# A change to a kernel

A Trainium2 kernel in Tile for eight cores. Each change is traced through the code before it is run; then its result is given, and at the end why.

## The inputs

From the reference program:

~~~python
kernel_name = 'mk_cond_seq_d2_seqx_r2_fd05ed'
~~~

The reference program's inputs, by name, type and shape, before any split over the cores:

~~~text
x: bfloat16 [2, 2048, 512]
cond_1024: bfloat16 [2, 512]
L0_cond_Wm: bfloat16 [512, 3072]
L0_cond_bm: bfloat16 [3072]
L0_cond_Lam_re: bfloat16 [128]
L0_cond_Lam_im: bfloat16 [128]
L0_cond_B_re: bfloat16 [128, 512]
L0_cond_B_im: bfloat16 [128, 512]
L0_cond_C_re: bfloat16 [512, 128]
L0_cond_C_im: bfloat16 [512, 128]
L0_cond_D_diag: bfloat16 [512]
L0_cond_log_step: bfloat16 [128]
L0_cond_Wc: bfloat16 [512, 1024]
L0_cond_bc: bfloat16 [1024]
L0_cond_W1: bfloat16 [512, 2048]
L0_cond_b1: bfloat16 [2048]
L0_cond_W2: bfloat16 [2048, 512]
L0_cond_b2: bfloat16 [512]
L1_cond_ln_g: bfloat16 [512]
L1_cond_ln_b: bfloat16 [512]
L1_cond_Wg: bfloat16 [512, 512]
L1_cond_bg: bfloat16 [512]
L1_cond_Wb: bfloat16 [512, 512]
L1_cond_bb: bfloat16 [512]
L1_cond_Wqkv: bfloat16 [1536, 512]
L1_cond_bqkv: bfloat16 [1536]
L1_cond_Wp: bfloat16 [512, 512]
L1_cond_bp: bfloat16 [512]
L1_cond_W1: bfloat16 [2048, 512]
L1_cond_b1: bfloat16 [2048]
L1_cond_W2: bfloat16 [512, 2048]
L1_cond_b2: bfloat16 [512]
~~~

## The kernel

This version passes the check below. Parts that the changes do not touch are left out, as marked.

~~~python
import contextlib
import math
import concourse.bass as bass
from concourse import mybir
from concourse.kernels.custom_comms.operand import DstId, remote_transfer
from concourse.libnrt import PhysicalAddress, get_dma_mask_from_physical, logical_to_physical_core_id
from concourse.masks import make_identity
ACT = mybir.ActivationFunctionType
ALU = mybir.AluOpType
F32 = mybir.dt.float32
BF = mybir.dt.bfloat16
ds = bass.ds
W8 = ("core_a", "core_b", "hbm")
W4 = ("core_b", "hbm")
GROUPS = [list(range(8))]
MAGIC = 12582912.0
EXP_SHIFT = -40.0
HK = 2080
def input_shard_spec():
    return {
        "x": ("core_a", W4, None),
        "L0_cond_Wm": (None, W8),
        "L0_cond_bm": (W8,),
        "L0_cond_Wc": (None, W8),
        "L0_cond_bc": (W8,),
        "L1_cond_Wg": (W4, None),
        "L1_cond_Wb": (W4, None),
        "L1_cond_bg": (W4,),
        "L1_cond_bb": (W4,),
    }
def chip_core(arm, rank):
    base = arm.logical - arm.logical % 8
    return logical_to_physical_core_id(base + rank, arm.node_id_4, trn_type="TRN2")
def dst_id(phys):
    pa = PhysicalAddress.from_phys(phys)
    return DstId(rid=pa.rid, pnc=pa.pnc)
def kernel(tc, ins, outs):
    nc = tc.nc
    V, S, G, T, SY = nc.vector, nc.scalar, nc.gpsimd, nc.tensor, nc.sync
# ... lines 40 to 42 left out
    def P(name, shape, dt=F32):
        return per.tile(shape, dt, name=name)
    ident = P("ident", [128, 128], BF)
    yy = P("yy", [128, 4, 512])
    qT = P("qT", [128, 4, 512], BF)
    kv = P("kv", [128, 2, HK], BF)
    kvr = P("kvr", [128, 2, 3, HK], BF)
    oall = P("oall", [128, 8, 512], BF)
    odram = nc.dram_tensor("odram", [3, 8, 128, 512], BF)
    WpT = P("WpT", [128, 4, 512], BF)
    Grow = P("Grow", [128, 512])
    Srow = P("Srow", [128, 512])
    Brow = P("Brow", [128, 512])
    gff = P("gff", [128, 512])
    W2 = P("W2", [128, 16, 512], BF)
    WT = P("WT", [128, 3, 4, 512], BF)
    h3 = P("h3", [128, 4, 512], BF)
    nr = P("nr", [128, 4, 512], BF)
    cols = P("cols", [128, 64])
    rws = P("rws", [128, 16])
    rwb = P("rwb", [128, 16], BF)
    rowT = P("rowT", [16, 128], BF)
    bpT = P("bpT", [4, 128], BF)
# ... lines 66 to 88 left out
    W1 = w1p.tile([128, 4, 2048], BF, name="W1")
# ... lines 90 to 96 left out
    def Q(name, shape, dt=F32):
        return sp.tile(shape, dt, name=name)
    def mmt():
        return pmm.tile([128, 512], F32, name="mm", tag="mm")
    def trt():
        return ptr.tile([128, 1024], BF, name="tr", tag="tr")
# ... lines 103 to 122 left out
    cc = glob.enter_context(tc.collective(
        replica_groups=GROUPS, shared_outs=[cg[:], gall[:], zall[:], kvr[:], oall[:], odram[:, :, :, :]], sems=13))
    man = contextlib.ExitStack()
    man.enter_context(tc.manual_schedule())
    def bcast(slot, dst, src):
        inc = cc.remote_dma_broadcast_einops(dst[:], src[:], remote_sem=cc.sems[slot], repeat="R p f -> S p R f")
        cc.wait_inc(cc.sems[slot], inc, acquire=[dst[:]])
    def vec_rows(nm):
        return ins[nm][:].rearrange("(t p) -> t p", p=128)
# ... lines 132 to 135 left out
        G.dma_start(out=rowsL[i:i + 1, :], in_=vec_rows(nm))
    make_identity(nc, ident[:])
    G.iota(ioa[:, 0:512], pattern=[[1, 512]], base=0, channel_multiplier=0, allow_small_or_imprecise_dtypes=True)
    def ld_x(t):
        SY.dma_start(out=x_sb[:, t, :], in_=ins["x"][0, 128 * t:128 * t + 128, :])
# ... lines 141 to 156 left out
    for i, (v_, m_) in enumerate(((1.0, 1.0), (512.0, 1.0), (1024.0, 513.0), (1536.0, 1025.0))):
# ... lines 158 to 161 left out
    def ln_stats(src):
        st = wk.tile([128, 6], F32, name="st", tag="st")
        mv = wk.tile([128, 2], F32, name="mv", tag="mv")
        V.bn_stats(st[:], src)
        V.bn_aggr(mv[:], st[:])
        V.tensor_scalar(mv[:, 1:2], mv[:, 1:2], 1e-5, None, op0=ALU.add)
        return mv
    def ln_rstd(mv):
        rs = wk.tile([128, 1], F32, name="rs", tag="rs")
        G.tensor_tensor(rs[:], mv[:, 1:2], mhalf[:], op=ALU.pow)
        return rs
    def ln_norm(dst, src, mv, rs):
        V.tensor_scalar(dst, src, mv[:, 0:1], rs, op0=ALU.subtract, op1=ALU.mult)
    def ln_apply(src, dst):
        mv = ln_stats(src)
        ln_norm(dst, src, mv, ln_rstd(mv)[:])
    def evac_scaled(dst, src, scale, shift, on_act):
        if on_act and shift is None:
            S.activation(dst, src, ACT.Copy, scale=scale)
        elif on_act:
            S.activation(dst, src, ACT.Identity, scale=scale, bias=shift)
        elif shift is None:
            V.tensor_scalar(dst, src, scale, None, op0=ALU.mult)
        else:
            V.tensor_scalar(dst, src, scale, shift, op0=ALU.mult, op1=ALU.add)
    def ln_norm_act(dst, src, mv, rs):
        nm = wk.tile([128, 1], F32, name="nm", tag="nm")
        G.tensor_scalar(nm[:], mv[:, 0:1], rs, -1.0, op0=ALU.mult, op1=ALU.mult)
        S.activation(dst, src, ACT.Identity, scale=rs, bias=nm[:])
    def ln_stats2(s0, s1):
        st = [wk.tile([128, 6], F32, name="st", tag="st") for _ in range(2)]
        mv = wk.tile([128, 2, 2], F32, name="mv2", tag="mv2")
        V.bn_stats(st[0][:], s0)
        V.bn_stats(st[1][:], s1)
        for i in range(2):
            V.bn_aggr(mv[:, i, :], st[i][:])
        V.tensor_scalar(mv[:, :, 1], mv[:, :, 1], 1e-5, None, op0=ALU.add)
        return mv
    def ln_rstd2(mv):
        rs = wk.tile([128, 2], F32, name="rs2", tag="rs2")
        G.tensor_tensor(rs[:], mv[:, :, 1], mhalf[:].to_broadcast([128, 2]), op=ALU.pow)
        return [(mv[:, i, :], rs[:, i:i + 1]) for i in range(2)]
    def half_T_mm(hf, tiles):
        for t in range(2):
            for d in range(4):
                T.transpose(tiles[d // 2][:, 256 * (d % 2) + 128 * t:256 * (d % 2) + 128 * t + 128],
                            nr[:, 2 * hf + t, 128 * d:128 * d + 128], ident[:])
    def half_T(hf, tiles, dst, scale, shift, act=(0, 1)):
        half_T_mm(hf, tiles)
        for d in (0, 2, 1, 3):
            evac_scaled(dst[:, d, 256 * hf:256 * hf + 256], tiles[d // 2][:, 256 * (d % 2):256 * (d % 2) + 256], scale[:, d:d + 1],
                        None if shift is None else shift[:, d:d + 1], act[d // 2])
    def warm(n):
        wt = mmt()
        for _ in range(n):
            T.matmul(wt[:], ident[:], wsrc, start=True, stop=True)
    colC = Q("colC", [128, 4])
    colL = Q("colL", [128, 3])
# ... lines 220 to 230 left out
    BT = Q("BT", [128, 2, 4, 128], BF)
    zz = Q("zz", [128, 2, 512], BF)
    th = zz[:].rearrange("p a b -> p (a b)").bitcast(F32)
    pm = mmt()
    tTv = tT[:].rearrange("p (b t) -> p t b", b=2)
    def cond_mm(j):
        for t in range(4):
            w = Wm[:, t, 128 * j:128 * j + 128] if j < 3 else Wc[:, t, :]
            T.matmul(pm[:, 2 * j:2 * j + 2], w, tTv[:, t, :], start=(t == 0), stop=(t == 3), skip_group_check=True)
    pa = trt()
    T.transpose(pa[:, 0:8], rowsC[:], ident[0:8, 0:8])
    V.tensor_copy(tT[:], pa[:, 0:8])
    st1 = [wk.tile([128, 6], F32, name="st", tag="st") for _ in range(4)]
    mv1 = [wk.tile([128, 2, 2], F32, name="mv2", tag="mv2") for _ in range(2)]
    def ln1_aggr(k):
        for i in range(2):
            V.bn_aggr(mv1[k][:, i, :], st1[2 * k + i][:])
        V.tensor_scalar(mv1[k][:, :, 1], mv1[k][:, :, 1], 1e-5, None, op0=ALU.add)
    V.bn_stats(st1[0][:], x_sb[:, 0, :])
    pM = trt()
    T.transpose(pM[:, 0:4], rowsM[:], ident[0:4, 0:4])
    for j in range(4):
        cond_mm(j)
    pL = mmt()[:].bitcast(BF)
    T.transpose(pL[:, 0:3], rowsL[:], ident[0:3, 0:3])
    V.tensor_copy(colC[:], pM[:, 0:4])
    V.tensor_tensor(cgs[:].rearrange("p (j b) -> p j b", b=2), pm[:, 0:8].rearrange("p (j b) -> p j b", b=2),
                    colC[:].unsqueeze(2).to_broadcast([128, 4, 2]), op=ALU.add)
    bcast(0, cg, cgs)
    G.memset(Cc[:, :, :, 0:1], 0.0)
    G.memset(rowsB[:, 0:1], 0.0)
    for i, nm in enumerate(("L0_cond_C_re", "L0_cond_C_im")):
        SY.dma_start(out=Cc[:, i, :, :], in_=ins[nm][:, :].rearrange("(t p) c -> p t c", p=128))
    offB = {}
# ... lines 265 to 275 left out
    for i in range(2):
        V.bn_aggr(mv1[0][:, i, :], st1[i][:])
    V.tensor_scalar(sm[:, 4:5], tu, MAGIC, MAGIC, op0=ALU.add, op1=ALU.subtract)
    V.tensor_scalar(mv1[0][:, :, 1], mv1[0][:, :, 1], 1e-5, None, op0=ALU.add)
    V.tensor_tensor(tu, tu, sm[:, 4:5], op=ALU.subtract)
    V.tensor_tensor(a_, lre, dt_, op=ALU.mult)
    n01 = ln_rstd2(mv1[0])
# ... lines 283 to 293 left out
    def ln1_T(t):
        for d in range(4):
            T.transpose(pu_t[d // 2][:, 512 * (d % 2) + 128 * t:512 * (d % 2) + 128 * t + 128], nr[:, t, 128 * d:128 * d + 128], ident[:])
    V.tensor_scalar(ph[:, 0:512], th, MAGIC, MAGIC, op0=ALU.add, op1=ALU.subtract)
    V.tensor_tensor(ph[:, 0:512], th, ph[:, 0:512], op=ALU.subtract)
    ln_norm_act(nr[:, 3, :], x_sb[:, 3, :], *n23[1])
    ln_norm(nr[:, 2, :], x_sb[:, 2, :], *n23[0])
# ... lines 301 to 303 left out
    G.tensor_scalar(phs[:], phv[:], MAGIC, None, op0=ALU.add)
    G.tensor_scalar(phs[:], phs[:], MAGIC, None, op0=ALU.subtract)
    G.tensor_tensor(ph[:, 512:516], phv[:], phs[:], op=ALU.subtract)
    warm(6)
    pB = mmt()[:].bitcast(BF)
    for i, Bm in enumerate((Bre, Bim)):
        for d in range(4):
            T.transpose(pB[:, 512 * i + 128 * d:512 * i + 128 * d + 128], Bm[:, 128 * d:128 * d + 128], ident[:])
    ln1_T(0)
    ln1_T(1)
# ... lines 314 to 318 left out
    nc.scalar.preload_act_table_set("trig_and_small")
    pb = mmt()[:].bitcast(BF)
    T.transpose(pb[:, 0:nB], rowsB[0:nB, :], ident[0:nB, 0:nB])
    warm(2)
    def bcol(nm, n):
        return colB[:, offB[nm]:offB[nm] + n]
# ... lines 325 to 345 left out
    for i in range(2):
        pu = mmt()
        for d in range(4):
            T.matmul(pu[:], BT[:, i, d, :], uT[:, d, :], start=(d == 0), stop=(d == 3))
# ... lines 350 to 353 left out
    for d in range(4):
        V.tensor_scalar(Gdg[:, d, :], ident[:], mflat[:, 8 + d:9 + d], None, op0=ALU.mult)
    V.tensor_tensor(Dg, bcol("L0_cond_D_diag", 4), mflat[:, 8:12], op=ALU.mult)
    for d in range(4):
        V.tensor_scalar(Ddg[:, d, :], ident[:], Dg[:, d:d + 1], None, op0=ALU.mult)
    pC = [mmt(), mmt()]
    for i in range(2):
        for d in range(4):
            T.matmul(pC[i][:, 128 * d:128 * d + 128], Cc[:, i, d, :], Gdg[:, d, :], start=True, stop=True, skip_group_check=True)
    nr_, ni_, den = sm[:, 8:9], sm[:, 9:10], sm[:, 5:6]
    c2r, c2i, c2in, c2rn = sm[:, 16:17], sm[:, 17:18], sm[:, 18:19], sm[:, 19:20]
# ... lines 365 to 375 left out
    G.tensor_tensor(sm[:, 15:16], ni_, lre, op=ALU.mult)
    G.tensor_tensor(sm[:, 15:16], sm[:, 14:15], sm[:, 15:16], op=ALU.subtract)
    G.tensor_tensor(c2r, sm[:, 13:14], sm[:, 11:12], op=ALU.mult)
    G.tensor_tensor(c2in, sm[:, 15:16], sm[:, 11:12], op=ALU.mult)
# ... lines 380 to 395 left out
    for j in range(3):
        n = 3 - j
        st0 = (1 + j) * 4
        for Tb, mu in ((TabA, muA), (TabB, muB)):
            G.tensor_copy(Tb[:, st0:st0 + 5 * (n - 1) + 1:5, :], mu[:, 1 + j:2 + j, :].to_broadcast([128, n, 2]))
    Cg = Q("Cg", [128, 2, 512], BF)
    G.tensor_tensor(Cg[:, 0, :], Ctm[:, 0, :], Ctm[:, 1, :], op=ALU.add)
    def tmp(k):
        return tw.tile([128, 512], BF, name="tmp" + k, tag="tmp" + k)
    vv = Q("vv", [128, 2, 512], BF)
    zend = Q("zend", [128, 2])
    rb = rr.to_broadcast([128, 512])
    tA, tB, tC, tD = tmp("a"), tmp("b"), tmp("a"), tmp("b")
    V.tensor_tensor(tA[:], Ub[:, 0, :], cosT, op=ALU.mult)
# ... lines 410 to 412 left out
    V.tensor_tensor(vv[:, 0, :], tA[:], tB[:], op=ALU.add)
    V.tensor_tensor(vv[:, 1, :], tD[:], tC[:], op=ALU.subtract)
    for i in range(2):
        V.tensor_tensor_scan(zz[:, i, :], rb, vv[:, i, :], 0.0, op0=ALU.mult, op1=ALU.add)
# ... lines 417 to 425 left out
    G.tensor_tensor(Aff, Aff, t1, op=ALU.mult)
    G.tensor_tensor(Bff, ccol[:, 4:8], t1, op=ALU.mult)
    G.tensor_tensor(Bff, Bff, mflat[:, 12:16], op=ALU.add)
    G.tensor_copy(ones[:], ident[0:16, 0:16].unsqueeze(2).to_broadcast([16, 16, 128]))
    xs = Q("xs", [128, 2, 512], BF)
    tA, tB, tC, tD = tmp("a"), tmp("b"), tmp("a"), tmp("b")
    V.tensor_tensor(tA[:], zz[:, 0, :], cosT, op=ALU.mult)
    V.tensor_tensor(tB[:], zz[:, 1, :], sinT, op=ALU.mult)
    V.tensor_tensor(Cg[:, 1, :], Ctm[:, 2, :], Ctm[:, 3, :], op=ALU.add)
    V.tensor_tensor(xs[:, 0, :], tA[:], tB[:], op=ALU.subtract)
    V.tensor_tensor(tC[:], zz[:, 0, :], sinT, op=ALU.mult)
    V.tensor_tensor(tD[:], zz[:, 1, :], cosT, op=ALU.mult)
    V.tensor_tensor(xs[:, 1, :], tC[:], tD[:], op=ALU.add)
    WTv = WT[:].rearrange("p c d n -> p (c d n)")
    WpTv = WpT[:].rearrange("p d n -> p (d n)")
    def wtrans(k, pw):
        for m in range(8):
            idx = 8 * k + m
            c, d, g = idx // 16, (idx // 4) % 4, idx % 4
            T.transpose(pw[:, 128 * m:128 * m + 128], Wq[:, c, g, 128 * d:128 * d + 128], ident[:])
    def wptrans(k, pw):
        for m in range(8):
            idx = 8 * k + m
            d, o = idx // 4, idx % 4
            T.transpose(pw[:, 128 * m:128 * m + 128], Wp[:, o, 128 * d:128 * d + 128], ident[:])
    def wt_out(k, pw):
        if k < 6:
            S.activation(WTv[:, 1024 * k:1024 * k + 1024], pw, ACT.Copy)
        else:
            S.activation(WpTv[:, 1024 * (k - 6):1024 * (k - 6) + 1024], pw, ACT.Copy, scale=1.0 / math.sqrt(512.0))
    def wt_do(k, pw):
        (wtrans if k < 6 else wptrans)(k % 6, pw)
        wt_out(k, pw)
    pys = [mmt() for _ in range(4)]
    for t in range(4):
        tt = slice(128 * t, 128 * t + 128)
        T.matmul(pys[t][:], ident[:], x_sb[:, t, :], start=True, stop=False, skip_group_check=True)
        for d in range(4):
            T.matmul(pys[t][:, 128 * d:128 * d + 128], uT[:, d, tt], Ddg[:, d, :], start=False, stop=False, skip_group_check=True)
    for k in (2, 3):
        wt_do(k, trt()[:])
    for k in (0, 1):
        wt_do(k, mmt()[:].bitcast(BF))
    for k in (4, 5):
        wt_do(k, trt()[:])
    for i in range(2):
        for t in range(4):
            T.matmul(pys[t][:], xs[:, i, 128 * t:128 * t + 128], Cg[:, i, :], start=False, stop=False, skip_group_check=True)
        wt_do(6 + i, mmt()[:].bitcast(BF))
    warm_to = trt()[:].bitcast(F32)
    for _ in range(3):
        T.matmul(warm_to, ident[:], wsrc, start=True, stop=True)
    nc.scalar.preload_act_table_set("gelu_apprx_tanh_and_others")
    Xi = Q("Xi", [128, 3])
    jk = Q("jk", [128, 8])
    zo = zall[:, ds(vb_i * 4, 4), :]
    for i, Tb in enumerate((TabA, TabB)):
        V.scalar_tensor_tensor(jk[:].rearrange("p (s t) -> p s t", t=2), Tb[:, ds(vc_i * 4, 4), :], 1.0, zo, op0=ALU.mult, op1=ALU.mult, accum_out=Xi[:, i:i + 1])
    V.tensor_scalar(Xi[:, 2:3], Xi[:, 1:2], -1.0, None, op0=ALU.mult)
    CX = Q("CX", [128, 2, 512], BF)
# ... lines 486 to 494 left out
    for t in range(4):
        SY.dma_start(out=W1[:, :, 512 * t:512 * t + 512], in_=ins["L0_cond_W1"][:, 512 * t:512 * t + 512].rearrange("(d p) c -> p d c", p=128))
        if t == 1:
            SY.dma_start(out=Wg[:], in_=ins["L1_cond_Wg"][:, :])
            SY.dma_start(out=Wb[:], in_=ins["L1_cond_Wb"][:, :])
            SY.dma_start(out=cbc[:], in_=ins["cond_1024"][:, :].partition_broadcast(128))
            SY.dma_start(out=b2row[:], in_=ins["L0_cond_b2"][:].unsqueeze(0))
            SY.dma_start(out=bqkv[:], in_=ins["L1_cond_bqkv"][:].rearrange("(g p c) -> p g c", p=128, c=3))
    for t in range(4):
        SY.dma_start(out=W2[:, 4 * t:4 * t + 4, :], in_=ins["L0_cond_W2"][512 * t:512 * t + 512, :].rearrange("(t p) c -> p t c", p=128))
    for t in range(4):
        for i, Tx in enumerate((Tre, Tim)):
            T.matmul(pys[t][:], Tx[:, 128 * t:128 * t + 128], CX[:, i, :], start=False, stop=(i == 1), skip_group_check=True)
    warm(8)
    nT = hTn = None
    hp_pool = []
    def ln2(hf):
        t0, t1_ = 2 * hf, 2 * hf + 1
        m0 = ln_stats(pys[t0][:])
        r0_ = ln_rstd(m0)
        m1 = ln_stats(pys[t1_][:])
        r1_ = ln_rstd(m1)
        ln_norm_act(nr[:, t0, :], pys[t0][:], m0, r0_[:])
        ln_norm(nr[:, t1_, :], pys[t1_][:], m1, r1_[:])
    nT = x_sb
    ln2(0)
    half_T(0, (trt(), trt()), nT, Aff, Bff)
    for t in range(2):
        S.activation(yy[:, t, :], pys[t][:], ACT.Copy)
    ln2(1)
    gb = Q("gb", [128, 2])
    junk = tmp("a")
    ownc = cbc[:, ds(vb_i, 1), :].rearrange("p o n -> p (o n)")
    V.scalar_tensor_tensor(junk[:], Wg[:], 1.0, ownc, op0=ALU.mult, op1=ALU.mult, accum_out=gb[:, 0:1])
    V.scalar_tensor_tensor(junk[:], Wb[:], 1.0, ownc, op0=ALU.mult, op1=ALU.mult, accum_out=gb[:, 1:2])
    V.tensor_tensor(gb[:], gb[:], colB[:, 0:2], op=ALU.add)
    bcast(2, gall, gb)
    V.tensor_copy(bqc[:], bqkv[:])
    def bc_row(dst, base, rt_):
        pr = mmt()
        for d in range(4):
            T.matmul(pr[:, 128 * d:128 * d + 128], ones[0:rt_.shape[0], base + d, :], rt_[:], start=True, stop=True, skip_group_check=True)
        V.tensor_copy(dst[:], pr[:])
    def rows_a():
        V.tensor_copy(gam[:], gall[:, ds(vb_i * 4, 4), :])
        gcol, btcol = gam[:, :, 0], gam[:, :, 1]
        V.tensor_tensor(rws[:, 4:8], gcol, bcol("L1_cond_ln_g", 4), op=ALU.mult)
        V.tensor_tensor(t1, gcol, bcol("L1_cond_ln_b", 4), op=ALU.mult)
        V.tensor_tensor(rws[:, 8:12], t1, btcol, op=ALU.add)
        V.tensor_copy(rws[:, 0:4], mflat[:, 20:24])
        V.memset(rws[:, 12:16], 0.0)
        V.tensor_copy(rwb[:], rws[:])
        V.tensor_copy(shb[:], rws[:, 8:12])
        prow = mmt()[:].bitcast(BF)
        T.transpose(prow[0:16, 0:128], rwb[:], ident[:])
        V.tensor_copy(rowT[:], prow[0:16, 0:128])
    def rows_b1():
        psb = mmt()
        for i, c in enumerate((0, 2)):
            for g in range(4):
                for d in range(4):
                    T.matmul(psb[:, 4 * i + g:4 * i + g + 1], WT[:, c, d, 128 * g:128 * g + 128], shb[:, d:d + 1], start=(d == 0), stop=(d == 3), skip_group_check=True)
        V.tensor_tensor(qb[:], psb[:, 0:4], bqc[:, :, 0], op=ALU.add)
        V.tensor_tensor(vbc[:], psb[:, 4:8], bqc[:, :, 2], op=ALU.add)
    def rows_b2():
        psb2 = mmt()
        for o in range(4):
            for d in range(4):
                T.matmul(psb2[:, o:o + 1], WpT[:, d, 128 * o:128 * o + 128], vbc[:, d:d + 1], start=(d == 0), stop=(d == 3), skip_group_check=True)
        V.tensor_tensor(bpc[:], psb2[:, 0:4], bcol("L1_cond_bp", 4), op=ALU.add)
    def rows_c1():
        pbt = mmt()[:].bitcast(BF)
        T.transpose(pbt[0:4, 0:128], bpc[:], ident[:])
        V.tensor_copy(bpT[:], pbt[0:4, 0:128])
    def rows_c2():
        bc_row(Brow, 0, bpT)
        bc_row(Grow, 4, rowT)
        bc_row(Srow, 8, rowT)
    hT = h1p.tile([128, 16, 256], BF, name="hT")
    b1c = bcol("L0_cond_b1", 16)
    def ffn1(hf, f2s):
        cc_ = slice(256 * hf, 256 * hf + 256)
        for f2 in f2s:
            pf = mmt()
            for k in range(2):
                f = 2 * f2 + k
                for d in range(4):
                    T.matmul(pf[:, 256 * k:256 * k + 256], W1[:, d, 128 * f:128 * f + 128], nT[:, d, cc_], start=(d == 0), stop=(d == 3), skip_group_check=True)
            for k in range(2):
                f = 2 * f2 + k
                S.activation(hT[:, f, :], pf[:, 256 * k:256 * k + 256], ACT.Gelu_apprx_tanh, bias=b1c[:, f:f + 1])
    def ffn2_mm(pf, t, fs):
        if 0 in fs:
            T.matmul(pf[:], one1[:], b2row[:], start=True, stop=False, skip_group_check=True)
        for f in fs:
            T.matmul(pf[:], hT[:, f, 128 * (t % 2):128 * (t % 2) + 128], W2[:, f, :], start=False, stop=(f == 15), skip_group_check=True)
    def ffn2_out(pf, t):
        z = wz.tile([128, 512], F32, name="z", tag="z")
        V.tensor_tensor(z[:], pf[:], gff[:], op=ALU.mult)
        V.tensor_tensor(yy[:, t, :], yy[:, t, :], z[:], op=ALU.add)
        ln_apply(yy[:, t, :], nr[:, t, :])
    def kv_k(hf, pt, g2):
        for gg_ in range(2):
            for d in range(4):
                T.matmul(pt[:, 256 * gg_:256 * gg_ + 256], WT[:, 1, d, 128 * (2 * g2 + gg_):128 * (2 * g2 + gg_) + 128],
                         h3[:, d, 256 * hf:256 * hf + 256], start=(d == 0), stop=(d == 3), skip_group_check=True)
        V.tensor_copy(kv[:, hf, 512 * g2:512 * g2 + 512], pt[:])
    def kv_q(hf, pt, g2):
        for gg_ in range(2):
            g = 2 * g2 + gg_
            for d in range(4):
                T.matmul(pt[:, 256 * gg_:256 * gg_ + 256], WT[:, 0, d, 128 * g:128 * g + 128],
                         h3[:, d, 256 * hf:256 * hf + 256], start=(d == 0), stop=(d == 3), skip_group_check=True)
        for gg_ in range(2):
            g = 2 * g2 + gg_
            V.tensor_scalar(qT[:, g, 256 * hf:256 * hf + 256], pt[:, 256 * gg_:256 * gg_ + 256], qb[:, g:g + 1], None, op0=ALU.add)
    def kv_v(hf, pt, t2):
        t = 2 * hf + t2
        for d in range(4):
            T.matmul(pt[:], h3[:, d, 128 * t:128 * t + 128], WT[:, 2, d, :], start=(d == 0), stop=(d == 3))
        V.tensor_copy(kv[:, hf, 1024 + 528 * t2:1024 + 528 * t2 + 528].rearrange("p (h e) -> p h e", e=33)[:, :, 0:32],
                      pt[:].rearrange("p (h e) -> p h e", e=32))
    for hf in range(2):
        for t2 in range(2):
            G.memset(kv[:, hf, 1024 + 528 * t2:1024 + 528 * t2 + 528].rearrange("p (h e) -> p h e", e=33)[:, :, 32:33], 1.0)
    ffn1(0, range(2))
    half_T(1, (trt(), trt()), nT, Aff, Bff, (0, 0))
    for t in range(2, 4):
        S.activation(yy[:, t, :], pys[t][:], ACT.Copy)
    ffn1(0, range(2, 8))
    pf = mmt()
    ffn2_mm(pf, 0, range(8))
    rows_a()
    ffn2_mm(pf, 0, range(8, 16))
    bc_row(gff, 0, rowT)
    ffn2_out(pf, 0)
    pf = mmt()
    ffn2_mm(pf, 1, range(16))
    ffn2_out(pf, 1)
    ffn1(1, range(2))
    rows_b1()
    ffn1(1, range(2, 4))
    rows_b2()
    half_T(0, (trt(), trt()), h3, rws[:, 4:8], None, (0, 0))
    ffn1(1, range(4, 6))
    for g2 in range(2):
        kv_k(0, mmt(), g2)
    ffn1(1, range(6, 8))
    nc.scalar.preload_act_table_set("exp_and_others")
    for g2 in range(2):
        kv_q(0, mmt(), g2)
    rows_c1()
    for t2 in range(2):
        kv_v(0, mmt(), t2)
    rows_c2()
    man.close()
    s5s.close()
    ps.close()
    ats = contextlib.ExitStack()
    at = ats.enter_context(tc.sbuf_pool(name="att", bufs=1))
    ptp = ats.enter_context(tc.sbuf_pool(name="pt", bufs=7))
    fp = ats.enter_context(tc.sbuf_pool(name="fin", bufs=2))
    scp = ats.enter_context(tc.psum_pool(name="sc", bufs=2))
    acp = ats.enter_context(tc.psum_pool(name="acc", bufs=1))
    msp = ats.enter_context(tc.psum_pool(name="msc", bufs=1))
    part = at.tile([128, 4, 4, 132], F32, name="part")
    oTs = at.tile([128, 4, 512], BF, name="oTs")
    def misc():
        return msp.tile([128, 512], F32, name="ms", tag="ms")
    def send_kv(slot, hf, a, b):
        for arm in tc.SwitchCoreId([mybir.EngineType.Pool], n=512):
            r = arm.logical % 8
            peers = [chip_core(arm, r // 4 * 4 + (r % 4 - j) % 4) for j in (1, 2, 3)]
            for pd in peers:
                assert get_dma_mask_from_physical(arm.pa.phys, pd) == 0xFFFF
            cc.remote_dma_fused([remote_transfer(
                dst_ids=[dst_id(pd) for pd in peers], dma_engine_mask=0xFFFF, remote_sem=cc.sems[slot].sem,
                src=kv[:, hf, a:b], dsts=[kvr[:, hf, j, a:b] for j in range(3)])])
        cc.wait_inc(cc.sems[slot], 48, acquire=[kvr[:, hf, j, a:b] for j in range(3)])
    def send_out(slot, qt, ob):
        for arm in tc.SwitchCoreId([mybir.EngineType.Pool], n=512):
            r = arm.logical % 8
            root = chip_core(arm, 0)
            cc.remote_dma_fused([remote_transfer(
                dst_ids=[dst_id(root)], dma_engine_mask=get_dma_mask_from_physical(arm.pa.phys, root),
                remote_sem=cc.sems[slot].sem, src=ob[:], dst=oall[:, r, :] if qt == 3 else odram[qt, r, :, :])])
            if r == 0:
                tot = sum(get_dma_mask_from_physical(chip_core(arm, q), root).bit_count() for q in range(8))
                cc.wait_inc(cc.sems[slot], tot, acquire=[oall[:]] if qt == 3 else [odram[qt, :, :, :]])
        for arm in tc.SwitchCoreId([mybir.EngineType.SP], n=512):
            if arm.logical % 8 == 0:
                if qt == 3:
                    SY.dma_start(out=out.rearrange("b (c q p) d -> q p (b c) d", c=4, q=4)[qt, :, :, :], in_=oall[:])
                else:
                    SY.dma_start(out=out.rearrange("b (c q p) d -> q (b c) p d", c=4, q=4)[qt, :, :, :], in_=odram[qt, :, :, :])
    send_kv(3, 0, 0, 1024)
    send_kv(4, 0, 1024, HK)
    def ksrc(hf, s, g, h4, kt):
        base = kv[:, hf, :] if s < 0 else kvr[:, hf, s, :]
        return base[32 * h4:32 * h4 + 32, 256 * g + 128 * kt:256 * g + 128 * kt + 128]
    def vsrc(hf, s, h, kt):
        base = kv[:, hf, :] if s < 0 else kvr[:, hf, s, :]
        return base[:, 1024 + 528 * kt + 33 * h:1024 + 528 * kt + 33 * h + 33]
    tasks = []
    def visit(q0, nq, hf, g, srcs, have, done):
        vis = {"q0": q0, "nq": nq, "g": g, "have": have, "done": done, "open": False}
        items = [(vis, 4 * g + h4, hf, s) for s in srcs for h4 in range(4)]
        items[-1][0]["last"] = len(tasks) + len(items) - 1
        tasks.extend(items)
    for g in range(4):
        visit(0, 2, 0, g, [(-1,)], False, False)
    for g in range(4):
        visit(0, 2, 0, g, [(0,), (1,), (2,)], True, False)
    nB_units = len(tasks) // 3
    for g in range(4):
        visit(2, 2, 0, g, [(-1,), (0,), (1,), (2,)], False, False)
    for g in range(4):
        visit(0, 2, 1, g, [(-1,), (0,), (1,), (2,)], True, True)
    for qt in (2, 3):
        for g in range(4):
            visit(qt, 1, 1, g, [(-1, 0), (1, 2)], True, True)
    units = [list(range(i, min(i + 3, len(tasks)))) for i in range(0, len(tasks), 3)]
    def blocks(tk):
        vis, h, hf, s = tk
        return [(src, kt) for src in s for kt in range(2)]
    def emit_S(u):
        st = scp.tile([128, 1536], F32, name="sT", tag="sT")
        todo = []
        for i, n in enumerate(u):
            vis, h, hf, s = tasks[n]
            w = 128 * vis["nq"]
            for j, (src, kt) in enumerate(blocks(tasks[n])):
                todo.append((j, i, h, hf, src, kt, vis["q0"], w))
        todo.sort(key=lambda z: (z[0], z[1]))
        for j, i, h, hf, src, kt, q0, w in todo:
            g, h4 = h // 4, h % 4
            T.matmul(st[:, 512 * i + w * j:512 * i + w * j + w], ksrc(hf, src, g, h4, kt),
                     qT[32 * h4:32 * h4 + 32, g, 128 * q0:128 * q0 + w], start=True, stop=True, tile_position=(32 * h4, 0))
        p = ptp.tile([128, 1536], BF, name="p", tag="p")
        n_ = 512 * len(u)
        S.activation(p[:, 0:n_], st[:, 0:n_], ACT.Exp, bias=nb[:])
        return p
    def finish_group(qt, g):
        ov = part[:, qt, g, :].rearrange("p (h e) -> p h e", e=33)
        rl = fp.tile([128, 4], F32, name="rl", tag="rl")
        V.reciprocal(rl[:], ov[:, :, 32])
        on = fp.tile([128, 128], BF, name="on", tag="on")
        V.tensor_tensor(on[:].rearrange("p (h e) -> p h e", e=32), ov[:, :, 0:32], rl[:].unsqueeze(2).to_broadcast([128, 4, 32]), op=ALU.mult)
        pt_ = misc()[:].bitcast(BF)
        T.transpose(pt_[:, 0:128], on[:], ident[:])
        V.tensor_copy(oTs[:, qt, 128 * g:128 * g + 128], pt_[:, 0:128])
        if g == 3:
            finish_rows(qt)
    def finish_rows(qt):
        pw = misc()
        for d in range(4):
            T.matmul(pw[:], oTs[:, qt, 128 * d:128 * d + 128], WpT[:, d, :], start=(d == 0), stop=(d == 3))
        h1 = fp.tile([128, 512], F32, name="h1", tag="h1")
        V.tensor_tensor(h1[:], pw[:], yy[:, qt, :], op=ALU.add)
        n_ = fp.tile([128, 512], F32, name="n_", tag="n_")
        ln_apply(h1[:], n_[:])
        G.tensor_tensor(h1[:], h1[:], Srow[:], op=ALU.add)
        V.tensor_tensor(n_[:], n_[:], Grow[:], op=ALU.mult)
        ob = fp.tile([128, 512], BF, name="ob", tag="ob")
        V.tensor_tensor(ob[:], n_[:], h1[:], op=ALU.add)
        send_out(7 + qt, qt, ob)
    cur = {}
    def emit_PV(u, p):
        for i, n in enumerate(u):
            tk = tasks[n]
            vis, h, hf, s = tk
            w = 128 * vis["nq"]
            h4 = h % 4
            if not vis["open"]:
                cur["acc"] = acp.tile([128, 264], F32, name="ac", tag="ac")
            acc = cur["acc"]
            for j, (src, kt) in enumerate(blocks(tk)):
                for q in range(vis["nq"]):
                    T.matmul(acc[:, 132 * q + 33 * h4:132 * q + 33 * h4 + 33], p[:, 512 * i + w * j + 128 * q:512 * i + w * j + 128 * q + 128],
                             vsrc(hf, src, h, kt), start=not vis["open"], stop=True, skip_group_check=True)
                    vis["open"] = True
            if n == vis["last"]:
                q0, nq, g = vis["q0"], vis["nq"], vis["g"]
                dst = part[:, q0:q0 + nq, g, :]
                src_ = acc[:, 0:132 * nq].rearrange("p (q e) -> p q e", q=nq)
                if vis["have"]:
                    V.tensor_tensor(dst, src_, dst, op=ALU.add)
                else:
                    V.tensor_copy(dst, src_)
                if vis["done"]:
                    for q in range(q0, q0 + nq):
                        finish_group(q, g)
    for t in range(2):
        G.tensor_tensor(yy[:, t, :], yy[:, t, :], Brow[:], op=ALU.add)
    side = []
    hold = {}
    def add_ffn2(t):
        def first():
            hold["pf"] = misc()
            ffn2_mm(hold["pf"], t, range(0, 4))
        side.append(first)
        for k in (1, 2):
            side.append(lambda k=k: ffn2_mm(hold["pf"], t, range(4 * k, 4 * k + 4)))
        def last():
            ffn2_mm(hold["pf"], t, range(12, 16))
            ffn2_out(hold["pf"], t)
            G.tensor_tensor(yy[:, t, :], yy[:, t, :], Brow[:], op=ALU.add)
        side.append(last)
    add_ffn2(2)
    add_ffn2(3)
    side.append(lambda: half_T(1, (lambda m_: (m_[:, 0:512], m_[:, 512:1024]))(misc()[:].bitcast(BF)), h3, rws[:, 4:8], None, (0, 0)))
    for g2 in range(2):
        side.append(lambda g2=g2: kv_k(1, misc(), g2))
    side.append(lambda: send_kv(5, 1, 0, 1024))
    for g2 in range(2):
        side.append(lambda g2=g2: kv_q(1, misc(), g2))
    for t2 in range(2):
        side.append(lambda t2=t2: kv_v(1, misc(), t2))
    side.append(lambda: send_kv(6, 1, 1024, HK))
    prev = None
    for k, u in enumerate(units):
        p = emit_S(u)
        if prev:
            emit_PV(*prev)
        prev = (u, p)
        if side:
            side.pop(0)()
    emit_PV(*prev)
    glob.close()
    ats.close()
    ffs.close()
    top.close()
~~~

## The check

Each version is built for the chip and then run in the instruction-level simulator with its race detector on. The run must end, and the outputs must be finite and agree with the reference within bounds. A version can fail by a data race, a semaphore race, a deadlock, NaN or inf, wrong values, a read of memory that it has not written, or a refusal by the build. The simulator fills memory that was never written with NaN and refuses most reads of bytes that still belong to an earlier tile. Tile gives a tile its slot at its first write; tiles of one tag take their slots in the order in which the code first writes them, while other ready work may be reordered; a deadlock over slots is found when the kernel is built.

## Change 1, to the kernel above

~~~diff
--- before.py
+++ after.py
@@ -530,8 +530,8 @@
     V.tensor_tensor(gb[:], gb[:], colB[:, 0:2], op=ALU.add)
     bcast(2, gall, gb)
     V.tensor_copy(bqc[:], bqkv[:])
-    def bc_row(dst, base, rt_):
-        pr = mmt()
+    def bc_row(dst, base, rt_, new=None):
+        pr = (new or mmt)()
         for d in range(4):
             T.matmul(pr[:, 128 * d:128 * d + 128], ones[0:rt_.shape[0], base + d, :], rt_[:], start=True, stop=True, skip_group_check=True)
         V.tensor_copy(dst[:], pr[:])
@@ -563,13 +563,19 @@
                 T.matmul(psb2[:, o:o + 1], WpT[:, d, 128 * o:128 * o + 128], vbc[:, d:d + 1], start=(d == 0), stop=(d == 3), skip_group_check=True)
         V.tensor_tensor(bpc[:], psb2[:, 0:4], bcol("L1_cond_bp", 4), op=ALU.add)
     def rows_c1():
-        pbt = mmt()[:].bitcast(BF)
+        pbt = misc()[:].bitcast(BF)
         T.transpose(pbt[0:4, 0:128], bpc[:], ident[:])
         V.tensor_copy(bpT[:], pbt[0:4, 0:128])
-    def rows_c2():
-        bc_row(Brow, 0, bpT)
-        bc_row(Grow, 4, rowT)
-        bc_row(Srow, 8, rowT)
+    def send_kv(slot, hf, a, b):
+        for arm in tc.SwitchCoreId([mybir.EngineType.Pool], n=512):
+            r = arm.logical % 8
+            peers = [chip_core(arm, r // 4 * 4 + (r % 4 - j) % 4) for j in (1, 2, 3)]
+            for pd in peers:
+                assert get_dma_mask_from_physical(arm.pa.phys, pd) == 0xFFFF
+            cc.remote_dma_fused([remote_transfer(
+                dst_ids=[dst_id(pd) for pd in peers], dma_engine_mask=0xFFFF, remote_sem=cc.sems[slot].sem,
+                src=kv[:, hf, a:b], dsts=[kvr[:, hf, j, a:b] for j in range(3)])])
+        cc.wait_inc(cc.sems[slot], 48, acquire=[kvr[:, hf, j, a:b] for j in range(3)])
     hT = h1p.tile([128, 16, 256], BF, name="hT")
     b1c = bcol("L0_cond_b1", 16)
     def ffn1(hf, f2s):
@@ -593,25 +599,23 @@
         V.tensor_tensor(z[:], pf[:], gff[:], op=ALU.mult)
         V.tensor_tensor(yy[:, t, :], yy[:, t, :], z[:], op=ALU.add)
         ln_apply(yy[:, t, :], nr[:, t, :])
-    def kv_k(hf, pt, g2):
-        for gg_ in range(2):
-            for d in range(4):
-                T.matmul(pt[:, 256 * gg_:256 * gg_ + 256], WT[:, 1, d, 128 * (2 * g2 + gg_):128 * (2 * g2 + gg_) + 128],
-                         h3[:, d, 256 * hf:256 * hf + 256], start=(d == 0), stop=(d == 3), skip_group_check=True)
-        V.tensor_copy(kv[:, hf, 512 * g2:512 * g2 + 512], pt[:])
-    def kv_q(hf, pt, g2):
-        for gg_ in range(2):
+    def kq_mm(c, hf, pt, g2, gs=(0, 1)):
+        for gg_ in gs:
             g = 2 * g2 + gg_
             for d in range(4):
-                T.matmul(pt[:, 256 * gg_:256 * gg_ + 256], WT[:, 0, d, 128 * g:128 * g + 128],
+                T.matmul(pt[:, 256 * gg_:256 * gg_ + 256], WT[:, c, d, 128 * g:128 * g + 128],
                          h3[:, d, 256 * hf:256 * hf + 256], start=(d == 0), stop=(d == 3), skip_group_check=True)
+    def k_out(hf, pt, g2):
+        V.tensor_copy(kv[:, hf, 512 * g2:512 * g2 + 512], pt[:])
+    def q_out(hf, pt, g2):
         for gg_ in range(2):
             g = 2 * g2 + gg_
             V.tensor_scalar(qT[:, g, 256 * hf:256 * hf + 256], pt[:, 256 * gg_:256 * gg_ + 256], qb[:, g:g + 1], None, op0=ALU.add)
-    def kv_v(hf, pt, t2):
+    def v_mm(hf, pt, t2, dd=range(4)):
         t = 2 * hf + t2
-        for d in range(4):
-            T.matmul(pt[:], h3[:, d, 128 * t:128 * t + 128], WT[:, 2, d, :], start=(d == 0), stop=(d == 3))
+        for d in dd:
+            T.matmul(pt[:], h3[:, d, 128 * t:128 * t + 128], WT[:, 2, d, :], start=(d == 0), stop=(d == 3), skip_group_check=True)
+    def v_out(hf, pt, t2):
         V.tensor_copy(kv[:, hf, 1024 + 528 * t2:1024 + 528 * t2 + 528].rearrange("p (h e) -> p h e", e=33)[:, :, 0:32],
                       pt[:].rearrange("p (h e) -> p h e", e=32))
     for hf in range(2):
@@ -638,15 +642,16 @@
     half_T(0, (trt(), trt()), h3, rws[:, 4:8], None, (0, 0))
     ffn1(1, range(4, 6))
     for g2 in range(2):
-        kv_k(0, mmt(), g2)
+        pt = mmt()
+        kq_mm(1, 0, pt, g2)
+        k_out(0, pt, g2)
+    send_kv(3, 0, 0, 1024)
     ffn1(1, range(6, 8))
     nc.scalar.preload_act_table_set("exp_and_others")
     for g2 in range(2):
-        kv_q(0, mmt(), g2)
-    rows_c1()
-    for t2 in range(2):
-        kv_v(0, mmt(), t2)
-    rows_c2()
+        pt = mmt()
+        kq_mm(0, 0, pt, g2)
+        q_out(0, pt, g2)
     man.close()
     s5s.close()
     ps.close()
@@ -661,16 +666,6 @@
     oTs = at.tile([128, 4, 512], BF, name="oTs")
     def misc():
         return msp.tile([128, 512], F32, name="ms", tag="ms")
-    def send_kv(slot, hf, a, b):
-        for arm in tc.SwitchCoreId([mybir.EngineType.Pool], n=512):
-            r = arm.logical % 8
-            peers = [chip_core(arm, r // 4 * 4 + (r % 4 - j) % 4) for j in (1, 2, 3)]
-            for pd in peers:
-                assert get_dma_mask_from_physical(arm.pa.phys, pd) == 0xFFFF
-            cc.remote_dma_fused([remote_transfer(
-                dst_ids=[dst_id(pd) for pd in peers], dma_engine_mask=0xFFFF, remote_sem=cc.sems[slot].sem,
-                src=kv[:, hf, a:b], dsts=[kvr[:, hf, j, a:b] for j in range(3)])])
-        cc.wait_inc(cc.sems[slot], 48, acquire=[kvr[:, hf, j, a:b] for j in range(3)])
     def send_out(slot, qt, ob):
         for arm in tc.SwitchCoreId([mybir.EngineType.Pool], n=512):
             r = arm.logical % 8
@@ -687,8 +682,9 @@
                     SY.dma_start(out=out.rearrange("b (c q p) d -> q p (b c) d", c=4, q=4)[qt, :, :, :], in_=oall[:])
                 else:
                     SY.dma_start(out=out.rearrange("b (c q p) d -> q (b c) p d", c=4, q=4)[qt, :, :, :], in_=odram[qt, :, :, :])
-    send_kv(3, 0, 0, 1024)
-    send_kv(4, 0, 1024, HK)
+    man2 = contextlib.ExitStack()
+    man2.enter_context(tc.manual_schedule(engines={
+        mybir.EngineType.PE, mybir.EngineType.Activation, mybir.EngineType.DVE, mybir.EngineType.Pool}))
     def ksrc(hf, s, g, h4, kt):
         base = kv[:, hf, :] if s < 0 else kvr[:, hf, s, :]
         return base[32 * h4:32 * h4 + 32, 256 * g + 128 * kt:256 * g + 128 * kt + 128]
@@ -734,39 +730,65 @@
         n_ = 512 * len(u)
         S.activation(p[:, 0:n_], st[:, 0:n_], ACT.Exp, bias=nb[:])
         return p
-    def finish_group(qt, g):
-        ov = part[:, qt, g, :].rearrange("p (h e) -> p h e", e=33)
-        rl = fp.tile([128, 4], F32, name="rl", tag="rl")
-        V.reciprocal(rl[:], ov[:, :, 32])
-        on = fp.tile([128, 128], BF, name="on", tag="on")
-        V.tensor_tensor(on[:].rearrange("p (h e) -> p h e", e=32), ov[:, :, 0:32], rl[:].unsqueeze(2).to_broadcast([128, 4, 32]), op=ALU.mult)
-        pt_ = misc()[:].bitcast(BF)
-        T.transpose(pt_[:, 0:128], on[:], ident[:])
-        V.tensor_copy(oTs[:, qt, 128 * g:128 * g + 128], pt_[:, 0:128])
+    defer = []
+    def later(k, fn):
+        defer.append((k, fn))
+    def finish(k, q0, nq, g):
+        qs = range(q0, q0 + nq)
+        final = q0 == 3
+        on = fp.tile([128, 2, 128], BF, name="on", tag="on")
+        for i, qt in enumerate(qs):
+            ov = part[:, qt, g, :].rearrange("p (h e) -> p h e", e=33)
+            rl = fp.tile([128, 4], F32, name="rl", tag="rl")
+            V.reciprocal(rl[:], ov[:, :, 32])
+            V.tensor_tensor(on[:, i, :].rearrange("p (h e) -> p h e", e=32), ov[:, :, 0:32], rl[:].unsqueeze(2).to_broadcast([128, 4, 32]), op=ALU.mult)
+        def turn():
+            if final and g == 3:
+                pt_ = scp.tile([128, 1536], F32, name="sT", tag="sT")[:].bitcast(BF)
+            else:
+                pt_ = misc()[:].bitcast(BF)
+            for i in range(nq):
+                T.transpose(pt_[:, 128 * i:128 * i + 128], on[:, i, :], ident[:])
+            V.tensor_copy(oTs[:, q0:q0 + nq, 128 * g:128 * g + 128], pt_[:, 0:128 * nq].rearrange("p (q e) -> p q e", q=nq))
+        later(k + 1, turn)
+        if final and g == 2:
+            later(k + 2, lambda: wp_mm(3, range(3)))
         if g == 3:
-            finish_rows(qt)
-    def finish_rows(qt):
-        pw = misc()
-        for d in range(4):
-            T.matmul(pw[:], oTs[:, qt, 128 * d:128 * d + 128], WpT[:, d, :], start=(d == 0), stop=(d == 3))
+            if final:
+                later(k + 1, lambda: wp_mm(3, range(3, 4)))
+                later(k + 1, lambda: rows(3))
+            else:
+                for i, qt in enumerate(qs):
+                    later(k + 2 + 3 * i, lambda qt=qt: wp_mm(qt, range(2)))
+                    later(k + 3 + 3 * i, lambda qt=qt: wp_mm(qt, range(2, 4)))
+                    later(k + 3 + 3 * i, lambda qt=qt: rows(qt))
+    def wp_mm(qt, ds_):
+        if 0 in ds_:
+            hold["pw"] = misc()
+        for d in ds_:
+            T.matmul(hold["pw"][:], oTs[:, qt, 128 * d:128 * d + 128], WpT[:, d, :], start=(d == 0), stop=(d == 3), skip_group_check=True)
+    def rows(qt):
         h1 = fp.tile([128, 512], F32, name="h1", tag="h1")
-        V.tensor_tensor(h1[:], pw[:], yy[:, qt, :], op=ALU.add)
-        n_ = fp.tile([128, 512], F32, name="n_", tag="n_")
-        ln_apply(h1[:], n_[:])
-        G.tensor_tensor(h1[:], h1[:], Srow[:], op=ALU.add)
-        V.tensor_tensor(n_[:], n_[:], Grow[:], op=ALU.mult)
+        V.tensor_tensor(h1[:], hold["pw"][:], yy[:, qt, :], op=ALU.add)
+        hs = fp.tile([128, 512], F32, name="hs", tag="hs")
+        G.tensor_tensor(hs[:], h1[:], Srow[:], op=ALU.add)
+        mv = ln_stats(h1[:])
+        rs = ln_rstd(mv)
+        hm = fp.tile([128, 512], F32, name="hm", tag="hm")
+        V.scalar_tensor_tensor(hm[:], h1[:], mv[:, 0:1], Grow[:], op0=ALU.subtract, op1=ALU.mult)
         ob = fp.tile([128, 512], BF, name="ob", tag="ob")
-        V.tensor_tensor(ob[:], n_[:], h1[:], op=ALU.add)
+        V.scalar_tensor_tensor(ob[:], hm[:], rs[:], hs[:], op0=ALU.mult, op1=ALU.add)
         send_out(7 + qt, qt, ob)
     cur = {}
-    def emit_PV(u, p):
+    hold = {}
+    def emit_PV(k, u, p):
         for i, n in enumerate(u):
             tk = tasks[n]
             vis, h, hf, s = tk
             w = 128 * vis["nq"]
             h4 = h % 4
             if not vis["open"]:
-                cur["acc"] = acp.tile([128, 264], F32, name="ac", tag="ac")
+                cur["acc"] = acp.tile([128, 512], F32, name="ac", tag="ac")
             acc = cur["acc"]
             for j, (src, kt) in enumerate(blocks(tk)):
                 for q in range(vis["nq"]):
@@ -782,44 +804,85 @@
                 else:
                     V.tensor_copy(dst, src_)
                 if vis["done"]:
-                    for q in range(q0, q0 + nq):
-                        finish_group(q, g)
-    for t in range(2):
-        G.tensor_tensor(yy[:, t, :], yy[:, t, :], Brow[:], op=ALU.add)
+                    finish(k, q0, nq, g)
     side = []
-    hold = {}
+    def va(t2):
+        pt = misc() if t2 == 0 else acp.tile([128, 512], F32, name="ac", tag="ac")
+        v_mm(0, pt, t2)
+        v_out(0, pt, t2)
+    def first_v():
+        va(0)
+        va(1)
+        send_kv(4, 0, 1024, HK)
+    side += [None, first_v]
     def add_ffn2(t):
-        def first():
-            hold["pf"] = misc()
-            ffn2_mm(hold["pf"], t, range(0, 4))
-        side.append(first)
-        for k in (1, 2):
-            side.append(lambda k=k: ffn2_mm(hold["pf"], t, range(4 * k, 4 * k + 4)))
-        def last():
-            ffn2_mm(hold["pf"], t, range(12, 16))
-            ffn2_out(hold["pf"], t)
+        cuts = [0, 2, 5, 7, 10, 13, 16]
+        def piece(i):
+            if i == 0:
+                hold["pf"] = misc()
+            ffn2_mm(hold["pf"], t, range(cuts[i], cuts[i + 1]))
+            if i == 5:
+                ffn2_out(hold["pf"], t)
+        side.extend([lambda i=i: piece(i) for i in range(6)])
+    add_ffn2(2)
+    side.append(None)
+    add_ffn2(3)
+    side.append(rows_c1)
+    side.append(None)
+    def turn_b():
+        m_ = misc()[:].bitcast(BF)
+        half_T(1, (m_[:, 0:512], m_[:, 512:1024]), h3, rws[:, 4:8], None, (0, 0))
+    side.append(turn_b)
+    def add_kq(c, out_fn):
+        for g2 in range(2):
+            def piece(g2, i):
+                if i == 0:
+                    hold["kq"] = misc()
+                kq_mm(c, 1, hold["kq"], g2, (i,))
+                if i == 1:
+                    out_fn(1, hold["kq"], g2)
+            side.extend([lambda g2=g2, i=i: piece(g2, i) for i in range(2)])
+    add_kq(0, q_out)
+    q3, q4 = side[-2:]
+    side[-2:] = [lambda: (q3(), q4())]
+    def add_brow():
+        for t in range(4):
             G.tensor_tensor(yy[:, t, :], yy[:, t, :], Brow[:], op=ALU.add)
-        side.append(last)
-    add_ffn2(2)
-    add_ffn2(3)
-    side.append(lambda: half_T(1, (lambda m_: (m_[:, 0:512], m_[:, 512:1024]))(misc()[:].bitcast(BF)), h3, rws[:, 4:8], None, (0, 0)))
-    for g2 in range(2):
-        side.append(lambda g2=g2: kv_k(1, misc(), g2))
+    add_kq(1, k_out)
     side.append(lambda: send_kv(5, 1, 0, 1024))
-    for g2 in range(2):
-        side.append(lambda g2=g2: kv_q(1, misc(), g2))
     for t2 in range(2):
-        side.append(lambda t2=t2: kv_v(1, misc(), t2))
+        def vpiece(t2, i):
+            if i == 0:
+                hold["v"] = misc()
+            v_mm(1, hold["v"], t2, range(2 * i, 2 * i + 2))
+            if i == 1:
+                v_out(1, hold["v"], t2)
+        side.extend([lambda t2=t2, i=i: vpiece(t2, i) for i in range(2)])
     side.append(lambda: send_kv(6, 1, 1024, HK))
-    prev = None
-    for k, u in enumerate(units):
-        p = emit_S(u)
-        if prev:
-            emit_PV(*prev)
-        prev = (u, p)
+    side.append(lambda: bc_row(Brow, 0, bpT, misc))
+    side.append(add_brow)
+    side.append(lambda: bc_row(Grow, 4, rowT, misc))
+    side.append(None)
+    side.append(lambda: bc_row(Srow, 8, rowT, misc))
+    ps_ = {}
+    nU = len(units)
+    for k in range(nU + 2):
+        if k < nU:
+            ps_[k] = emit_S(units[k])
+        if k >= 2:
+            emit_PV(k, units[k - 2], ps_.pop(k - 2))
+        due = [f for kk, f in defer if kk <= k]
+        defer[:] = [(kk, f) for kk, f in defer if kk > k]
+        for f in due:
+            f()
         if side:
-            side.pop(0)()
-    emit_PV(*prev)
+            f = side.pop(0)
+            if f:
+                f()
+    while defer:
+        defer.sort(key=lambda z: z[0])
+        defer.pop(0)[1]()
+    man2.close()
     glob.close()
     ats.close()
     ffs.close()
~~~

### Trace

1. The hunks, in order.
- `bc_row` gains `new=None` and takes its bank from `(new or mmt)()`.
- `rows_c1` takes its bank from `misc` and `rows_c2` goes. `send_kv` moves up unchanged.
- `kv_k`/`kv_q`/`kv_v` split into `kq_mm`, `k_out`, `q_out`, `v_mm`, `v_out`.
- `send_kv(3, ...)` now sits inside `man`, after the K half. V half 0, `rows_c1` and the row broadcasts leave `man`.
- `man2` is a manual schedule over PE, Activation, DVE and Pool.
- `finish_group`/`finish_rows` become `finish`, `wp_mm`, `rows`, with a `defer` list. New `fp` tags are `hs` and `hm`; `n_` goes; `on` doubles.
- `ac` grows from 264 to 512 columns. PV lags S by two units. `side` is cut finer.

2. PSUM. `sc` is 1536 fp32 = 6144 bytes = 3 banks, times two = 6. `acc` is 512 fp32 = 2048 bytes = 1 bank, and `msc` is 1. The total is 8 of 8. A 264-column tile already occupied one padded bank, so nothing grows.

3. Task numbers. The first four visits give 4·4 = 16 tasks (0-15). The next give 48 (16-63), then 64 (64-127), then 64 (128-191), then 32 for qt 2 (192-223) and 32 for qt 3 (224-255). Units: 85 of three plus one of one = 86, so `k` runs 0..87.

4. `side` indices, one popped per k: 0 None, 1 `first_v`, 2-7 ffn2(2), 8 None, 9-14 ffn2(3), 15 `rows_c1`, 16 None, 17 `turn_b`, 18-19 q g2=0, 20 merged q g2=1, 21-24 k, 25 `send_kv(5)`, 26-29 v, 30 `send_kv(6)`, 31 Brow, 32 `add_brow`, 33 Grow, 34 None, 35 Srow. All end at k=35.

5. Is any operand read before its new writer? Own V half 0 is written at k=1; the first `emit_PV` is at k=2 with unit 0. Received K half 0 is first needed by task 16 in unit 5, after `send_kv(3)`; received V by its PV at k=7, after `send_kv(4)` at k=1. `qT` half 1 is first read by task 64, unit 21, in `emit_S` at k=21; the last `q_out` is at k=20. Keys of half 1 are first read by task 128, unit 42; `send_kv(5)` is at 25 and `send_kv(6)` at 30. Every read follows its write in the code, and the `acquire=` lists cover the received parts.

6. Rows. `bpT` is written at 15 and read at 31; `Brow` is read at 32. `yy` for t=2 and 3 gets its FFN sum at 7 and 14, each normalised there before the bias is added at 32, so `nr` does not include `Brow`. `add_brow` covers t 0..3 once each, replacing the two early adds and the two in `last`. The first `rows` comes far later (step 8), as do `Grow` and `Srow`.

7. Can `misc`, with one slot, deadlock in a fixed order? A second `misc` written while an older one still has matmuls to come would close a cycle on PE. Side pieces: `pf` is held over 2-7, then over 9-14; `rows_c1` stands at 15, `turn_b` at 17; `kq` over 18-19, then 20, 21-22, 23-24; `v` over 26-27 and 28-29; the Brow, Grow and Srow broadcasts stand at 31, 33 and 35. None overlap. `first_v` writes and reads its `misc` within k=1, and its `ac` tile before the first PV tile.

8. Deferred users of `misc`. The half-1 visits of q0=0 end in tasks 143, 159, 175, 191, units 47, 53, 58, 63, so `finish` is called at k=49, 55, 60, 65, after `side` is empty. Turns fall at 50, 56, 61, 66. `wp_mm(0)` opens at 67 and `rows(0)` closes it at 68; `wp_mm(1)` spans 70-71.
The qt=2 visits end in 199, 207, 215, 223, units 66, 69, 71, 74, so k=68, 71, 73, 76 and turns at 69, 72, 74, 77. The turn at 69 falls between the spans 67-68 and 70-71, and 72 after. `wp_mm(2)` spans 78-79.

9. The tail. The qt=3 visits end in 231, 239, 247, 255, units 77, 79, 82, 85, so k=79, 81, 84, 87; turns at 80, 82, 85. The turn at 80 follows the `rows(2)` of 79. `later(k + 2, lambda: wp_mm(3, range(3)))` opens `misc` at 86 and holds it. The turn for g=3 would collide, but it takes `scp.tile` under `final and g == 3`, and all S tiles are past by then. The drain has three entries of key 88; the stable sort keeps turn, `wp_mm(3, range(3, 4))`, `rows(3)`. The suspicion closes.

10. Accumulation. `wp_mm` has `start=(d == 0)` in its first piece and no other group in that bank until `rows` reads it; the same holds for `v_mm` and `ffn2_mm`. `kq_mm` starts a second column group in the same bank only after the first has ended; the Trainium skill's PSUM page says that `first_mm` clears the bits and not the data, so finished columns survive. PV keeps one start per visit, from `vis["open"]`.

11. Arithmetic of `rows`: `hm` = (h1 − mean)·Grow, `ob` = hm·rstd + (h1 + Srow). The old form was ((h1 − mean)·rstd)·Grow + h1 + Srow: equal up to rounding. `hs` is a separate tile, so Pool no longer overwrites `h1` while DVE reads it. Pool's operands are all SBUF. `scalar_tensor_tensor` has `[128,1]` scalars and SBUF tensors from partition 0.

12. `finish`: `on[:, i, :]` is written for each q, then `nq` transposes land in columns 0-127 and, with `nq` 2, 128-255 of a bf16 view, even runs on word boundaries. The copy reshapes `(q e)` to match `oTs[:, q0:q0+nq, ...]`. Closures bind arguments of `finish`, and `qt=qt` fixes the loop variable. At most two `on` tiles live at once. `p` tiles: k, k-1, k-2 live, three of seven slots.

13. Pool order. Each core sends before its `wait_inc` of 48 on the same slot, and slots 3-6 stay distinct. A core's send on one slot waits for data from its peers only on lower slots, so no cross-core cycle appears. In `send_out` only rank 0 waits, and the other ranks' sends do not depend on it. `send_kv(3)` stands after both `k_out` calls; its source columns 0-1023 of half 0 are never rewritten. How the builder treats a core switch inside a manual schedule is not printed.

14. Lifetimes. `rows_c1` and the `bc_row` calls for `Brow`, `Grow` and `Srow` now run after `s5s.close()`. `rowT`, `bpT` and the row tiles are `P` tiles. `bpc` and `ones` are declared in left-out lines, so their pool cannot be confirmed; if either is a `Q` tile the read would come after its pool has closed. `misc` and `hold` are looked up at call time, after their definitions.

15. Space. `fp` grows by `hs` 2 KiB and 256 bytes for `on`, twice: 4608 bytes per partition. The full total cannot be formed.

16. Weighing. The slot order on `misc` closes at every k, values agree, and writers precede readers. The riskiest new access is the last transpose while `hold["pw"]` is open, closed by the `scp.tile` branch. What remains is unseen: the home of `ones` and `bpc`, and switches under a manual schedule. The forecast is a pass.

Verdict before the run: it passes the check (chance of passing: 71 in 100).

### Result

The version passed the check.

## Why change 1 passed

A near version read memory that it had not written, or went out of bounds:

~~~text
concourse.bass_interp.WorkerFailure: Worker process crashed during simulation: 1 (exit code 1), 2 (exit code 1), 3 (exit code 1), 4 (exit code 1), 5 (exit code 1), 6 (exit code 1), 7 (exit code 1), 8 (exit code 1)
Worker 1 raised RuntimeError: Attempt to read data for sbuf tensor qT_99 (id: 8) accessed memory that's uninitialized
(The other workers' errors are in this exception's `raised`, and on stderr.)
~~~

From that version to this one:

~~~diff
--- before.py
+++ after.py
@@ -829,9 +829,8 @@
     add_ffn2(3)
     side.append(rows_c1)
-    side.append(lambda: bc_row(Brow, 0, bpT, misc))
+    side.append(None)
     def turn_b():
         m_ = misc()[:].bitcast(BF)
         half_T(1, (m_[:, 0:512], m_[:, 512:1024]), h3, rws[:, 4:8], None, (0, 0))
-    side.append(lambda: bc_row(Grow, 4, rowT, misc))
     side.append(turn_b)
     def add_kq(c, out_fn):
@@ -844,6 +843,7 @@
                     out_fn(1, hold["kq"], g2)
             side.extend([lambda g2=g2, i=i: piece(g2, i) for i in range(2)])
-    side.append(None)
     add_kq(0, q_out)
+    q3, q4 = side[-2:]
+    side[-2:] = [lambda: (q3(), q4())]
     def add_brow():
         for t in range(4):
@@ -860,5 +860,8 @@
         side.extend([lambda t2=t2, i=i: vpiece(t2, i) for i in range(2)])
     side.append(lambda: send_kv(6, 1, 1024, HK))
+    side.append(lambda: bc_row(Brow, 0, bpT, misc))
     side.append(add_brow)
+    side.append(lambda: bc_row(Grow, 4, rowT, misc))
+    side.append(None)
     side.append(lambda: bc_row(Srow, 8, rowT, misc))
     ps_ = {}
~~~

The easiest place to break is the fixed program order. `man2` keeps PE in the written order, and `emit_S(units[k])` comes before `f = side.pop(0)` and `f()` within each trip.

Query half 1 is first read by task 64, in unit 21 (tasks 63 to 65), so `q_out` for g2=0 must run by k=20. In this version `turn_b` is popped at 17, and the two pieces for g2=0 at 18 and 19. The merged `lambda: (q3(), q4())` at 20 handles g2=1, which task 96 in unit 32 needs first.

In the near version the Brow and Grow broadcasts sit before `turn_b` and a `None` before `add_kq(0, q_out)`. That puts `turn_b` at 18 and the g2=0 pieces at 20 and 21. The `q_out` at k=21 then follows the `emit_S` of k=21, whose score matmul is the read in the message, since in the printed code only `emit_S` reads `qT`: `qT_99` "accessed memory that's uninitialized".

The deciding rule comes from the code's order together with the message: a read issued before its writer in the code gets no dependency on it. Moving Grow behind the sends and dropping the `None` gain the two trips; merging the last two q pieces saves one more for what follows.

On a chip. No chip run of this version is shown, and a pass in the simulator leaves that open.

The trace in hindsight. The forecast was right. Step 5 decided it: task 64, unit 21, against `q_out` ending at 20, with the list of step 4; both recount correctly, though only the g2=0 write at 19 is tight. The `misc` spans of steps 7 to 9 recount too.

Step 13 is false in "In `send_out` only rank 0 waits": by default `cc.wait_inc` executes nothing and holds no engine. Rank 0 only announces a count, which its later reads of the `acquire=` buffers wait for. Its conclusion of no cycle stands.

Step 11 is false where it says that Pool "no longer overwrites `h1` while DVE reads it": in the old code Pool's write to `h1` was already ordered after DVE's reads by the tracked dependencies, so the separate `hs` only removes that wait.

Step 14 rested on left-out lines for `ones` and `bpc`; the pass settles that doubt, as it does the core switch under a manual schedule of step 13 and the space of step 15.

To carry over. Where work is spread one piece per trip over a fixed schedule, index each piece and check that its last write falls in a trip before the first read, counting the order inside the trip. An inserted or empty slot shifts every later writer.
